# A change to a kernel

A Trainium2 kernel in Tile for eight cores. Each change is traced through the code before it is run; then its result is given, and at the end why.

## The inputs

From the reference program:

~~~python
kernel_name = 'mk_decoder_postln_d1_seqx_r2_d1cd95'
~~~

The reference program's inputs, by name, type and shape, before any split over the cores:

~~~text
x: bfloat16 [4, 1024, 512]
ctx_1024: bfloat16 [4, 1024, 512]
L0_attn_wq: bfloat16 [512, 1024]
L0_attn_wk: bfloat16 [512, 1024]
L0_attn_wv: bfloat16 [512, 1024]
L0_attn_wo: bfloat16 [1024, 512]
L0_attn_rel_emb: bfloat16 [32, 16]
L0_xattn_Wq: bfloat16 [512, 512]
L0_xattn_bq: bfloat16 [512]
L0_xattn_Wk: bfloat16 [512, 512]
L0_xattn_bk: bfloat16 [512]
L0_xattn_Wv: bfloat16 [512, 512]
L0_xattn_bv: bfloat16 [512]
L0_xattn_Er: bfloat16 [1024, 32]
L0_ffn_Wg: bfloat16 [512, 16]
L0_ffn_bg: bfloat16 [16]
L0_ffn_w1: bfloat16 [16, 512, 512]
L0_ffn_b1: bfloat16 [16, 1]
L0_ffn_w2: bfloat16 [16, 512, 512]
L0_ffn_b2: bfloat16 [16, 1]
L0_ffn_w3: bfloat16 [16, 512, 512]
L0_ffn_b3: bfloat16 [16, 1]
~~~

## The kernel

This version passes the check below. Parts that the changes do not touch are left out, as marked.

~~~python
import concourse.bass as bass
from concourse import mybir
from concourse.libnrt import (
    TRN2_NUM_CORES_PER_NODE,
    PhysicalAddress,
    get_dma_mask_from_physical,
    logical_to_physical_core_id,
)
AF = mybir.ActivationFunctionType
ALU = mybir.AluOpType
AX = mybir.AxisListType
BF = mybir.dt.bfloat16
F32 = mybir.dt.float32
ET = mybir.EngineType
PSUM = bass.MemoryType.PSUM
# ... lines 16 to 21 stand in the diff
        "x": (b, None, None),
        "ctx_1024": (b, None, None),
        "L0_attn_wq": (None, "hbm"),
        "L0_attn_wk": (None, "hbm"),
        "L0_attn_wv": (None, "hbm"),
        "L0_attn_rel_emb": (None, "hbm"),
        "L0_xattn_Wq": ("hbm", None),
        "L0_xattn_Wk": ("hbm", None),
        "L0_xattn_Wv": ("hbm", None),
# ... lines 31 to 42 left out
def pair_plan(node_odd):
    phys = [
        logical_to_physical_core_id(i, node_odd, trn_type="TRN2")
        for i in range(TRN2_NUM_CORES_PER_NODE)
    ]
    plan = {}
    for lg, ps in enumerate(phys):
        taken, writes = 0, []
        for to in (lg - lg % 2, lg - lg % 2 + 1):
            free = get_dma_mask_from_physical(ps, phys[to]) & ~taken
            mine = [e for e in range(ENGINES) if free >> e & 1][: ENGINES // 2]
            mask = sum(1 << e for e in mine)
            taken |= mask
            writes.append((phys[to], mask))
        plan[ps] = (lg % 2, writes)
# ... lines 58 to 75 left out
    t = np.zeros((32, 1024), np.float32)
    t[b, np.arange(1024)] += 1.0
    t[15, :] -= 1.0
    return t
def kernel(tc, ins, outs):
    nc = tc.nc
    out = outs[0]
    x_d = ins["x"]
    c_d = ins["ctx_1024"]
# ... lines 85 to 90 stand in the diff
    import contextlib
    es = contextlib.ExitStack()
    with es:
        def pool(name, bufs=1, **kw):
            mine = contextlib.ExitStack()
            p = mine.enter_context(tc.tile_pool(name=name, bufs=bufs, **kw))
            closers[id(p)] = mine
            return p
        closers = {}
        def release(p):
            closers.pop(id(p)).close()
        keep = pool("keep")
        psum = pool("psum", space=PSUM)
        cpool = pool("consts")
        apool = pool("attn")
        def sc_tile(name="sc"):
            return psum.tile([128, 2, 512], F32, tag="sc", bufs=2, name=name)
        def mm_tile(dt=F32, name="mm"):
# ... lines 109 to 122 stand in the diff
            for arm in tc.SwitchCoreId([ET.Pool], n=n_arms):
                rank, writes = plans[arm.node_id_4 & 1][arm.pa.phys]
                transfers = []
                for phys, mask in writes:
                    pa = PhysicalAddress.from_phys(phys)
                    transfers.append(
                        bass.RemoteDMATransfer(
                            dma_engine_mask=mask,
                            srcs=[src],
                            dsts=[bass.Dst(slot_of(rank), rid=pa.rid, pnc=pa.pnc, write_sem=stream.sems[sem].sem)],
                            alu_op=bass.HOSTGEN_ALU_COPY,
                        )
                    )
                stream.remote_dma_fused(transfers)
            stream.wait_inc(stream.sems[sem], ENGINES, acquire=[dst])
        ident = cpool.tile([128, 128], BF, name="ident")
        nc.gpsimd.memset(ident[:], 1.0)
        nc.gpsimd.affine_select(
            out=ident[:], in_=ident[:], pattern=[[-1, 128]], compare_op=ALU.is_equal,
            fill=0.0, base=0, channel_multiplier=1,
        )
        flip = cpool.tile([128, 128], BF, name="flip")
        nc.gpsimd.memset(flip[:], 1.0)
        nc.gpsimd.affine_select(
            out=flip[:], in_=flip[:], pattern=[[1, 128]], compare_op=ALU.is_equal,
# ... lines 148 to 157 left out
        early = pool("early")
        xb = apool.tile([128, 8, 512], BF, name="xb")
        nc.sync.dma_start(out=xb[:, 0:4, :], in_=x_d[0][0:512, :].rearrange("(n p) d -> p n d", p=128))
        nc.scalar.dma_start(out=xb[:, 4:8, :], in_=x_d[0][512:1024, :].rearrange("(n p) d -> p n d", p=128))
        def load_rows(t, src, eng):
            eng.dma_start(out=t[:], in_=src.rearrange("(n p) d -> p n d", p=128))
        wk = early.tile([128, 4, 512], BF, name="wk")
        wq = early.tile([128, 4, 512], BF, name="wq")
        wv = early.tile([128, 4, 512], BF, name="wv")
        load_rows(wk, ins["L0_attn_wk"][:, :], nc.sync)
        load_rows(wq, ins["L0_attn_wq"][:, :], nc.scalar)
        load_rows(wv, ins["L0_attn_wv"][:, :], nc.sync)
        rel = early.tile([32, 8], BF, name="rel")
        nc.scalar.dma_start(out=rel[:], in_=ins["L0_attn_rel_emb"][:, :])
        oh_tab = nc.inline_tensor(onehot_np(), name="bucket_onehot")
        cb = early.tile([128, 8, 512], BF, name="cb")
        load_rows(cb, c_d[0], nc.sync)
        xw = {}
        for nm in ("Wk", "Wv", "Wq"):
            xw[nm] = early.tile([128, 2, 512], BF, name=f"raw{nm}")
            load_rows(xw[nm], ins[f"L0_xattn_{nm}"][:, :], nc.scalar)
        er = early.tile([128, 8, 32], BF, name="er")
        nc.scalar.dma_start(out=er[:], in_=ins["L0_xattn_Er"][:, :].rearrange("(n p) d -> p n d", p=128))
        bq = apool.tile([128, 2], BF, name="bq")
        bk = apool.tile([128, 2], BF, name="bk")
        bv = apool.tile([128, 256], BF, name="bv")
        with nc.allow_non_contiguous_dma(reason="tiny bias loads"):
            nc.scalar.dma_start(out=bq[:], in_=ins["L0_xattn_bq"][:].rearrange("(n p) -> p n", p=128))
            nc.scalar.dma_start(out=bk[:], in_=ins["L0_xattn_bk"][:].rearrange("(n p) -> p n", p=128))
        nc.scalar.dma_start(out=bv[:], in_=ins["L0_xattn_bv"][:].unsqueeze(0).broadcast_to([128, 256]))
        wo = apool.tile([128, 8, 512], BF, name="wo")
        load_rows(wo, ins["L0_attn_wo"][:, :], nc.sync)
        bqf = apool.tile([128, 2], F32, name="bqf")
        bkf = apool.tile([128, 2], F32, name="bkf")
        nc.vector.tensor_copy(bqf[:], bq[:])
        nc.vector.tensor_copy(bkf[:], bk[:])
        wg = keep.tile([128, 4, 8], BF, name="wg")
        nc.scalar.dma_start(out=wg[:], in_=ins["L0_ffn_Wg"][:, :].rearrange("(n p) e -> p n e", p=128))
        wgr = keep.tile([128, 4, 8, 16], BF, name="wgr")
        nc.gpsimd.tensor_copy(wgr[:], wg[:].unsqueeze(3).broadcast_to([128, 4, 8, 16]))
        bgr = keep.tile([128, 1], BF, name="bgr")
        nc.scalar.dma_start(
            out=bgr[:], in_=ins["L0_ffn_bg"][:].unsqueeze(1).broadcast_to([8, 16]).unsqueeze(2)
        )
        bgf = keep.tile([128, 1], F32, name="bgf")
        nc.gpsimd.tensor_copy(bgf[:], bgr[:])
        bb = keep.tile([128, 3, 8], BF, name="bb")
        for i, nm in enumerate(("b1", "b2", "b3")):
            nc.scalar.dma_start(out=bb[:, i, :], in_=ins[f"L0_ffn_{nm}"][:, 0].unsqueeze(0).broadcast_to([128, 8]))
        bbf = keep.tile([128, 3, 8], F32, name="bbf")
        nc.gpsimd.tensor_copy(bbf[:], bb[:])
        def transpose_block_row(dst, src, nblk, perm=None):
            ps = mm_tile(BF, "tr")
# ... lines 211 to 225 stand in the diff
        tps = sc_tile()
        for i in range(2):
            nc.tensor.matmul(tps[0:8, i, :], lhsT=rel[:, :], rhs=ohb[:, i * 512 : (i + 1) * 512], start=True, stop=True)
        nc.scalar.activation(tb_sb[:], tps[0:8, :, :].rearrange("p a b -> p (a b)"), AF.Exp)
        tb_d = nc.dram_tensor("tb_d", [8, 1024], BF)
        nc.sync.dma_start(out=tb_d[:, :], in_=tb_sb[:])
        T = apool.tile([128, 8, 768], BF, name="T")
        nc.sync.dma_start(
# ... lines 234 to 241 stand in the diff
        vf = apool.tile([128, 3, 8, 66], BF, name="vf")
        nc.gpsimd.memset(va[:, :, :, 64:66], 1.0)
        def proj_T(dst, w, hp, c):
            ps = mm_tile()
# ... lines 246 to 272 stand in the diff
                        lhsT=kT[64 * r : 64 * r + 64, hp, J * 128 : (J + 1) * 128],
# ... lines 274 to 280 stand in the diff
                if n:
                    off = 512 * c - 128 * J + 512
                    nc.vector.tensor_tensor(
                        out=P[:, :, 0:n], in0=P[:, :, 0:n], in1=T[:, 2 * hp : 2 * hp + 2, off : off + n], op=ALU.mult
                    )
                for r in range(2):
                    h = 2 * hp + r
                    V = vf[:, J - 5, h, 0:65] if far else va[:, J, h, 0:65]
                    for qb in range(4):
                        nc.tensor.matmul(
# ... lines 291 to 348 stand in the diff
                    ps[:, 0:256], lhsT=cT[:, db, tb * 128 : (tb + 1) * 128], rhs=wT["Wv"][:, db, :],
                    start=(db == 0), stop=(db == 3),
                )
            nc.vector.tensor_tensor(
# ... lines 353 to 408 stand in the diff
            nc.gpsimd.affine_select(
# ... lines 410 to 426 stand in the diff
                        sc[:, t, s:512], lhsT=k2T[r : r + 32, hb, J * 128 : (J + 1) * 128],
                        rhs=q2T[r : r + 32, hb, c * 512 + s : (c + 1) * 512], start=True, stop=True,
                        tile_position=(r, 0),
                    )
# ... lines 431 to 440 stand in the diff
                        nc.tensor.matmul(
# ... lines 442 to 483 stand in the diff
                nc.tensor.matmul(
                    g_ps[:, i, :], lhsT=wgr[:, db, :, :].rearrange("p e t -> p (e t)"), rhs=x2T[:, db, i * 512 : (i + 1) * 512],
                    start=(db == 0), stop=(db == 3),
                )
        L = mpool.tile([128, 1024], F32, tag="ta", name="L")
        nc.vector.tensor_scalar(
            out=L[:], in0=g_ps[:].rearrange("p a b -> p (a b)"), scalar1=bgf[:], scalar2=None, op0=ALU.add
        )
        mx = mpool.tile([128, 1], F32, name="mx")
        mn = mpool.tile([128, 1], F32, name="mn")
        nmx = mpool.tile([128, 1], F32, name="nmx")
        ssum = mpool.tile([128, 1], F32, name="ssum")
        nc.vector.tensor_reduce(mx[:], L[:], axis=AX.X, op=ALU.max)
        nc.vector.tensor_reduce(mn[:], L[:], axis=AX.X, op=ALU.min)
        nc.vector.tensor_scalar(out=nmx[:], in0=mx[:], scalar1=-1.0, scalar2=None, op0=ALU.mult)
        pe_ = mpool.tile([128, 1024], F32, tag="tb", name="pe_")
        nc.scalar.activation(pe_[:], L[:], AF.Exp, bias=nmx[:], accum_out=ssum[:])
        rsum = mpool.tile([128, 1], F32, name="rsum")
        nc.vector.reciprocal(rsum[:], ssum[:])
        val = mpool.tile([128, 1024], BF, name="val")
# ... lines 504 to 515 left out
            out=tri[:], in_=blk[:], pattern=[[1, 128]], compare_op=ALU.is_gt, fill=0.0, base=0, channel_multiplier=-1
        )
        one = cpool.tile([128, 1], BF, name="one")
        nc.gpsimd.memset(one[:], 1.0)
        t_ps = mm_tile()
        nc.tensor.matmul(t_ps[:, 0:1], lhsT=tri[:], rhs=one[:], start=True, stop=True)
        tix = cpool.tile([128, 1], F32, name="tix")
        nc.vector.tensor_copy(tix[:], t_ps[:, 0:1])
        lo = mn
# ... lines 525 to 531 stand in the diff
            )
            cnt = mpool.tile([128, 1], F32, name=f"cnt{rnd}")
            nc.vector.tensor_scalar(
                out=junk[:], in0=L[:], scalar1=thr[:], scalar2=0.0, op0=ALU.is_ge, op1=ALU.add, accum_out=cnt[:]
            )
            ge = mpool.tile([128, 1], BF, name=f"ge{rnd}")
            nc.vector.tensor_scalar(out=ge[:], in0=cnt[:], scalar1=128.0, scalar2=None, op0=ALU.is_ge)
            n_ps = mm_tile()
            nc.tensor.matmul(n_ps[:, 0:1], lhsT=blk[:], rhs=ge[:], start=True, stop=True)
            num = mpool.tile([128, 1], F32, name=f"num{rnd}")
            nc.vector.tensor_scalar(
                out=num[:], in0=n_ps[:, 0:1], scalar1=-1.0, scalar2=0.0, op0=ALU.add, op1=ALU.max
            )
            lo2 = mpool.tile([128, 1], F32, name=f"lo{rnd}")
            nc.vector.scalar_tensor_tensor(
                out=lo2[:], in0=num[:], scalar=step[:], in1=lo[:], op0=ALU.mult, op1=ALU.add
            )
            step2 = mpool.tile([128, 1], F32, name=f"step{rnd}")
            nc.vector.tensor_scalar(out=step2[:], in0=step[:], scalar1=1.0 / 16, scalar2=None, op0=ALU.mult)
            lo, step = lo2, step2
        mask = mpool.tile([128, 1024], BF, name="mask")
        nc.vector.tensor_scalar(out=mask[:], in0=L[:], scalar1=lo[:], scalar2=None, op0=ALU.is_ge)
        onesr = mpool.tile([128, 1024], BF, name="onesr")
        nc.gpsimd.memset(onesr[:], 1.0)
        cum = mpool.tile([128, 1024], F32, tag="tc", name="cum")
        nc.vector.tensor_tensor_scan(cum[:], onesr[:], mask[:], 0.0, ALU.mult, ALU.add)
        rk = mpool.tile([128, 1024], BF, name="rk")
        nc.vector.tensor_tensor(out=rk[:], in0=cum[:], in1=mask[:], op=ALU.mult)
        rk_d = nc.dram_tensor("rk_d", [8, 1024], BF)
        nc.sync.dma_start(out=rk_d[:, :], in_=rk[0:128:16, :])
        rkb = mpool.tile([128, 8, 1024], BF, name="rkb")
        for i, hh in enumerate((other, half)):
            nc.sync.dma_start(
                out=rkb[:, :, i * 512 : (i + 1) * 512],
                in_=rk_d[:, bass.ds(hh * 512, 512)].unsqueeze(0).broadcast_to([128, 8, 512]),
            )
        rkT = mpool.tile([128, 8, 8], F32, name="rkT")
        valT = mpool.tile([128, 8, 8], BF, name="valT")
        for src, dst in ((rk, rkT), (val, valT)):
            ps = mm_tile(BF, "tr")
            for tb in range(8):
                nc.tensor.transpose(ps[:, tb * 128 : (tb + 1) * 128], src[:, tb * 128 : (tb + 1) * 128], ident[:])
            nc.vector.tensor_copy(dst[:], ps[:, 0:1024].rearrange("p (t e c) -> p t e c", t=8, c=16)[:, :, :, 0])
        oh = mpool.tile([128, 8, 8, 128], BF, name="oh")
        for tb in range(8):
            for e in range(8):
                nc.vector.tensor_scalar(
                    out=oh[:, tb, e, :], in0=iota_b[:], scalar1=rkT[:, tb, e : e + 1], scalar2=None, op0=ALU.is_equal
                )
        vs_ps = mm_tile()
        for e in range(8):
            for tb in range(8):
                nc.tensor.matmul(
                    vs_ps[:, e : e + 1], lhsT=oh[:, tb, e, :], rhs=valT[:, tb, e : e + 1], start=(tb == 0), stop=(tb == 7)
# ... lines 586 to 592 stand in the diff
                ps = mm_tile()
                for tb in range(8):
                    nc.tensor.matmul(
                        ps[:], lhsT=x2[:, tb, db * 128 : (db + 1) * 128],
                        rhs=oh[:, tb, 4 * eg : 4 * eg + 4, :].rearrange("p e s -> p (e s)"),
                        start=(tb == 0), stop=(tb == 7),
                    )
                nc.any.tensor_copy(tokT[:, db, :], ps[:])
            for ee in range(4):
                e = 4 * eg + ee
                cur = tokT[:, :, ee * 128 : (ee + 1) * 128]
                for li, nm in enumerate(("w1", "w2")):
                    ps = mm_tile()
                    for ob in range(4):
                        for db in range(4):
                            nc.tensor.matmul(
                                ps[:, ob * 128 : (ob + 1) * 128], lhsT=wts[nm, e][:, db, ob * 128 : (ob + 1) * 128],
                                rhs=cur[:, db, :], start=(db == 0), stop=(db == 3),
                            )
                    hT = mpool.tile([128, 4, 128], BF, tag=f"h{li}", bufs=3, name="hT")
                    nc.scalar.activation(
                        hT[:].rearrange("p a b -> p (a b)"), ps[:], AF.Relu, bias=bbf[:, li, e : e + 1]
                    )
                    cur = hT
# ... lines 617 to 628 stand in the diff
            for e in range(8):
                nc.tensor.matmul(
                    ps, lhsT=ohT[:, e, sb * 128 : (sb + 1) * 128], rhs=h3[:, e, :], start=(e == 0), stop=(stop and e == 7)
                )
        for sb in range(4):
# ... lines 634 to 656 stand in the diff
        release(keep)
~~~

## The check

Each version is built for the chip and then run in the instruction-level simulator with its race detector on. The run must end, and the outputs must be finite and agree with the reference within bounds. A version can fail by a data race, a semaphore race, a deadlock, NaN or inf, wrong values, a read of memory that it has not written, or a refusal by the build. The simulator fills memory that was never written with NaN and refuses most reads of bytes that still belong to an earlier tile. Tile gives a tile its slot at its first write; tiles of one tag take their slots in the order in which the code first writes them, while other ready work may be reordered; a deadlock over slots is found when the kernel is built.

## Change 1, to the kernel above

~~~diff
--- before.py
+++ after.py
@@ -16,6 +16,7 @@
 CORES = 8
 ENGINES = 16
 EPS = 1e-5
+WSLOTS = 11
 def input_shard_spec():
     b = ("core_a", "core_b")
     return {
@@ -85,6 +86,9 @@
     pid_sp = nc.sync.partition_id()
     half = pid_sp % 2
     other = (pid_sp + 1) % 2
+    phys_of = [
+        [logical_to_physical_core_id(i, o, trn_type="TRN2") for i in range(TRN2_NUM_CORES_PER_NODE)] for o in range(2)
+    ]
     plan0, plan1 = pair_plan(0), pair_plan(1)
     n_arms = TRN2_NUM_CORES_PER_NODE if plan0 == plan1 else 4 * TRN2_NUM_CORES_PER_NODE
     plans = (plan0, plan1)
@@ -109,14 +113,14 @@
             return psum.tile([128, 512 if dt == F32 else 1024], dt, tag="mm", bufs=2, name=name)
         actx = [apool.tile([128, 8, 512], BF, name=f"actx{c}") for c in range(2)]
         o2all = [keep.tile([128, 2, 4, 256], BF, name=f"o2all{c}") for c in range(2)]
-        rbuf = keep.tile([128, 2, 4, 512], BF, name="rbuf")
-        final = nc.dram_tensor("final", [8, 4, 128, 512], BF)
         chips = [list(range(CORES))]
-        stream = es.enter_context(
+        coll = contextlib.ExitStack()
+        stream = coll.enter_context(
             tc.collective(
                 replica_groups=chips,
-                shared_outs=[actx[0][:], actx[1][:], o2all[0][:], o2all[1][:], rbuf[:], final[:]],
-                sems=6,
+                shared_outs=[actx[0][:], actx[1][:], o2all[0][:], o2all[1][:]],
+                sems=4,
+                alternate_barrier_sems=True,
             )
         )
         def pair_gather(src, dst, slot_of, sem):
@@ -211,15 +215,15 @@
             for b in range(nblk):
                 nc.tensor.transpose(ps[:, b * 128 : (b + 1) * 128], src[:, b * 128 : (b + 1) * 128], (perm or ident)[:])
             nc.any.tensor_copy(dst, ps[:, 0 : nblk * 128].rearrange("p (b f) -> p b f", f=128))
-        def layernorm(dst, ps):
+        def layernorm(dst, src):
             st = keep.tile([128, 6], F32, name="ln_st", bufs=4)
             mv = keep.tile([128, 2], F32, name="ln_mv", bufs=4)
             rs = keep.tile([128, 1], F32, name="ln_rs", bufs=4)
-            nc.vector.bn_stats(st[:], ps)
+            nc.vector.bn_stats(st[:], src)
             nc.vector.bn_aggr(mv[:], st[:])
-            nc.vector.tensor_scalar(out=rs[:], in0=mv[:, 1:2], scalar1=EPS, scalar2=None, op0=ALU.add)
+            nc.gpsimd.tensor_scalar(out=rs[:], in0=mv[:, 1:2], scalar1=EPS, scalar2=None, op0=ALU.add)
             nc.gpsimd.tensor_tensor(out=rs[:], in0=rs[:], in1=mhalf[:], op=ALU.pow)
-            nc.vector.tensor_scalar(out=dst, in0=ps, scalar1=mv[:, 0:1], scalar2=rs[:], op0=ALU.subtract, op1=ALU.mult)
+            nc.vector.tensor_scalar(out=dst, in0=src, scalar1=mv[:, 0:1], scalar2=rs[:], op0=ALU.subtract, op1=ALU.mult)
         ohb = early.tile([32, 1024], BF, name="ohb")
         nc.gpsimd.dma_start(out=ohb[:], in_=oh_tab[:, :])
         tb_sb = early.tile([8, 1024], BF, name="tb_sb")
@@ -234,8 +238,6 @@
             out=T[:], in_=bass.AP(tensor=tb_d[:, :].tensor, offset=0, ap=[[1, 128], [1024, 8], [1, 768]])
         )
         xT = early.tile([128, 4, 1024], BF, name="xT")
-        for tb in range(8):
-            transpose_block_row(xT[:, :, tb * 128 : (tb + 1) * 128], xb[:, tb, :], 4, flip)
         qT = apool.tile([128, 4, 1024], BF, name="qT")
         kT = apool.tile([128, 4, 1024], BF, name="kT")
         va = apool.tile([128, 8, 8, 66], BF, name="va")
@@ -246,27 +248,32 @@
             step = -1 if dst is qT else 1
             for db in range(4):
                 nc.tensor.matmul(
-                    ps[:], lhsT=w[:, db, hp * 128 : (hp + 1) * 128], rhs=xT[:, db, c * 512 : (c + 1) * 512].rearrange("p (b f) -> p b f", f=128)[:, :, ::step],
+                    ps[:], lhsT=w[:, db, hp * 128 : (hp + 1) * 128],
+                    rhs=xT[:, db, c * 512 : (c + 1) * 512].rearrange("p (b f) -> p b f", f=128)[:, :, ::step],
                     start=(db == 0), stop=(db == 3),
                 )
-            nc.any.tensor_copy(dst[:, hp, c * 512 : (c + 1) * 512], ps[:])
+            nc.vector.tensor_copy(dst[:, hp, c * 512 : (c + 1) * 512], ps[:])
         def proj_v(tb):
             ps = mm_tile()
             for db in range(4):
                 nc.tensor.matmul(
                     ps[:], lhsT=xT[:, db, tb * 128 : (tb + 1) * 128], rhs=wv[:, db, :], start=(db == 0), stop=(db == 3)
                 )
-            nc.any.tensor_copy(va[:, tb, :, 0:64], ps[:].rearrange("p (h d) -> p h d", d=64))
+            nc.vector.tensor_copy(va[:, tb, :, 0:64], ps[:].rearrange("p (h d) -> p h d", d=64))
             if tb >= 5:
                 nc.gpsimd.tensor_tensor(
                     out=vf[:, tb - 5, :, :], in0=va[:, tb, :, :], in1=T[:, :, 0:1].broadcast_to([128, 8, 66]), op=ALU.mult
                 )
         recs = keep.tile([128, 128], F32, name="recs")
         cown = [apool.tile([128, 4, 512], BF, name=f"cown{c}") for c in range(2)]
-        def self_attn(c, hp):
-            acc = [psum.tile([128, 4, 66], F32, tag="acc", bufs=2, name=f"acc{r}") for r in range(2)]
-            for J in range(8):
-                sc = sc_tile()
+        scale2 = 32.0 ** -0.5
+        class SelfBlock:
+            def __init__(self, c, hp):
+                self.c, self.hp, self.steps = c, hp, 8
+                self.sc, self.acc = {}, None
+            def scores(self, J):
+                c, hp = self.c, self.hp
+                sc = self.sc[J] = sc_tile()
                 for r in range(2):
                     nc.tensor.matmul(
                         sc[:, r, :],
@@ -274,7 +281,12 @@
                         rhs=qT[64 * r : 64 * r + 64, hp, c * 512 : (c + 1) * 512],
                         start=True, stop=True,
                     )
-                P = apool.tile([128, 2, 512], BF, tag="P", bufs=4, name="P")
+            def finish(self, J):
+                c, hp = self.c, self.hp
+                if J == 0:
+                    self.acc = [psum.tile([128, 4, 66], F32, tag="acc", bufs=2, name=f"acc{r}") for r in range(2)]
+                acc, sc = self.acc, self.sc.pop(J)
+                P = apool.tile([128, 2, 512], BF, tag="P", bufs=3, name="P")
                 nc.scalar.activation(P[:], sc[:], AF.Exp)
                 far = J >= 4 * c + 5
                 n = 0 if far else max(0, min(4, J + 2 - 4 * c)) * 128
@@ -291,58 +303,51 @@
                             acc[r][:, qb, 0:65], lhsT=P[:, r, qb * 128 : (qb + 1) * 128], rhs=V,
                             start=(J == 0 and qb == 0), stop=(J == 7), skip_group_check=True,
                         )
-            cn = apool.tile([128, 4, 128], BF, tag="cn", bufs=2, name="cn")
-            for r in range(2):
-                k = ((c * 4 + hp) * 2 + r) * 4
-                nc.vector.reciprocal(recs[:, k : k + 4].unsqueeze(2), acc[r][:, :, 64:65])
-                nc.vector.tensor_tensor(
-                    out=cn[:, :, 64 * r : 64 * r + 64], in0=acc[r][:, :, 0:64],
-                    in1=recs[:, k : k + 4].unsqueeze(2).broadcast_to([128, 4, 64]), op=ALU.mult,
-                )
-            ps = mm_tile(BF, "tr")
-            for qb in range(4):
-                nc.tensor.transpose(ps[:, qb * 128 : (qb + 1) * 128], cn[:, qb, :], ident[:])
-            nc.vector.tensor_copy(cown[c][:, hp, :], ps[:, 0:512])
-        for hp in range(4):
-            for cc_ in range(2):
-                proj_T(kT, wk, hp, cc_)
-            proj_T(qT, wq, hp, 0)
-            if hp == 0:
-                for tb in range(8):
-                    proj_v(tb)
-            self_attn(0, hp)
-        pair_gather(cown[0][:], actx[0][:], lambda r: actx[0][:, 4 * r : 4 * r + 4, :], 0)
+            def close(self):
+                c, hp, acc = self.c, self.hp, self.acc
+                cn = apool.tile([128, 4, 128], BF, tag="cn", bufs=2, name="cn")
+                for r in range(2):
+                    k = ((c * 4 + hp) * 2 + r) * 4
+                    nc.vector.reciprocal(recs[:, k : k + 4].unsqueeze(2), acc[r][:, :, 64:65])
+                    nc.vector.tensor_tensor(
+                        out=cn[:, :, 64 * r : 64 * r + 64], in0=acc[r][:, :, 0:64],
+                        in1=recs[:, k : k + 4].unsqueeze(2).broadcast_to([128, 4, 64]), op=ALU.mult,
+                    )
+                ps = mm_tile(BF, "tr")
+                for qb in range(4):
+                    nc.tensor.transpose(ps[:, qb * 128 : (qb + 1) * 128], cn[:, qb, :], ident[:])
+                nc.vector.tensor_copy(cown[c][:, hp, :], ps[:, 0:512])
+                if hp == 3:
+                    pair_gather(cown[c][:], actx[c][:], lambda r: actx[c][:, 4 * r : 4 * r + 4, :], c)
         cT = early.tile([128, 4, 1024], BF, name="cT")
         wT = {nm: apool.tile([128, 4, 256], BF, name=f"T{nm}") for nm in xw}
-        for nm in ("Wk", "Wv", "Wq"):
-            for eb in range(2):
-                transpose_block_row(wT[nm][:, :, eb * 128 : (eb + 1) * 128], xw[nm][:, eb, :], 4)
-        for tb in range(8):
-            transpose_block_row(cT[:, :, tb * 128 : (tb + 1) * 128], cb[:, tb, :], 4)
         er4 = early.tile([128, 8, 4, 32], BF, name="er4")
         nc.gpsimd.tensor_copy(er4[:], er[:].unsqueeze(2).broadcast_to([128, 8, 4, 32]))
         erT = apool.tile([128, 1024], BF, name="erT")
-        for g in range(2):
-            transpose_block_row(
-                erT[:, g * 512 : (g + 1) * 512].rearrange("p (b f) -> p b f", f=128),
-                er4[:, 4 * g : 4 * g + 4, :, :].rearrange("p a b c -> p (a b c)"), 4,
-            )
         k2T = apool.tile([128, 2, 1024], BF, name="k2T")
         q2T = apool.tile([128, 2, 1024], BF, name="q2T")
         v2 = apool.tile([128, 8, 8, 34], BF, name="v2")
         nc.gpsimd.memset(v2[:, :, :, 32:34], 1.0)
-        for hb in range(2):
-            for c in range(2):
-                ps = mm_tile()
-                for db in range(4):
-                    nc.tensor.matmul(
-                        ps[:], lhsT=wT["Wk"][:, db, hb * 128 : (hb + 1) * 128], rhs=cT[:, db, c * 512 : (c + 1) * 512],
-                        start=(db == 0), stop=(db == 3),
-                    )
-                nc.vector.tensor_scalar(
-                    out=k2T[:, hb, c * 512 : (c + 1) * 512], in0=ps[:], scalar1=bkf[:, hb : hb + 1], scalar2=None, op0=ALU.add
-                )
-        for tb in range(8):
+        def u_wT(nm, eb):
+            transpose_block_row(wT[nm][:, :, eb * 128 : (eb + 1) * 128], xw[nm][:, eb, :], 4)
+        def u_cT(tb):
+            transpose_block_row(cT[:, :, tb * 128 : (tb + 1) * 128], cb[:, tb, :], 4)
+        def u_erT(g):
+            transpose_block_row(
+                erT[:, g * 512 : (g + 1) * 512].rearrange("p (b f) -> p b f", f=128),
+                er4[:, 4 * g : 4 * g + 4, :, :].rearrange("p a b c -> p (a b c)"), 4,
+            )
+        def u_k2(hb, c):
+            ps = mm_tile()
+            for db in range(4):
+                nc.tensor.matmul(
+                    ps[:], lhsT=wT["Wk"][:, db, hb * 128 : (hb + 1) * 128], rhs=cT[:, db, c * 512 : (c + 1) * 512],
+                    start=(db == 0), stop=(db == 3),
+                )
+            nc.vector.tensor_scalar(
+                out=k2T[:, hb, c * 512 : (c + 1) * 512], in0=ps[:], scalar1=bkf[:, hb : hb + 1], scalar2=None, op0=ALU.add
+            )
+        def u_v2(tb):
             ps = mm_tile()
             for db in range(4):
                 nc.tensor.matmul(
@@ -353,56 +358,55 @@
                 out=v2[:, tb, :, 0:32], in0=ps[:, 0:256].rearrange("p (h d) -> p h d", d=32),
                 in1=bv[:].rearrange("p (h d) -> p h d", d=32), op=ALU.add,
             )
-        for hp in range(4):
-            proj_T(qT, wq, hp, 1)
-        release(early)
-        xpool = pool("cross", reuse_waits="tile")
-        for hp in range(4):
-            self_attn(1, hp)
-        pair_gather(cown[1][:], actx[1][:], lambda r: actx[1][:, 4 * r : 4 * r + 4, :], 1)
         x1 = keep.tile([128, 8, 512], BF, name="x1")
-        qer_d = {}
+        x1T = {}
+        def u_wo(tb):
+            c, qb = tb // 4, tb % 4
+            ps = mm_tile()
+            for ib in range(8):
+                nc.tensor.matmul(
+                    ps[:], lhsT=actx[c][:, ib, qb * 128 : (qb + 1) * 128], rhs=wo[:, ib, :], start=(ib == 0), stop=(ib == 7)
+                )
+            y = keep.tile([128, 512], F32, name="y", bufs=2)
+            nc.vector.tensor_tensor(out=y[:], in0=ps[:], in1=xb[:, tb, :], op=ALU.add)
+            layernorm(x1[:, tb, :], y[:])
+        def u_x1T(tb):
+            c, qb = tb // 4, tb % 4
+            if qb == 0:
+                x1T[c] = apool.tile([128, 4, 512], BF, tag="x1T", name="x1T")
+            transpose_block_row(x1T[c][:, :, qb * 128 : (qb + 1) * 128], x1[:, tb, :], 4)
+        def u_q2(hb, c):
+            ps = mm_tile()
+            for db in range(4):
+                nc.tensor.matmul(
+                    ps[:], lhsT=wT["Wq"][:, db, hb * 128 : (hb + 1) * 128], rhs=x1T[c][:, db, :],
+                    start=(db == 0), stop=(db == 3),
+                )
+            nc.vector.tensor_scalar(
+                out=q2T[:, hb, c * 512 : (c + 1) * 512], in0=ps[:], scalar1=bqf[:, hb : hb + 1], scalar2=None, op0=ALU.add
+            )
         relsb = {}
-        def post_attn(c):
-            x1T = apool.tile([128, 4, 512], BF, tag="x1T", name="x1T")
-            for qb in range(4):
-                tb = 4 * c + qb
-                ps = mm_tile()
-                nc.tensor.matmul(ps[:], lhsT=ident[:], rhs=xb[:, tb, :], start=True, stop=False)
-                for ib in range(8):
-                    nc.tensor.matmul(
-                        ps[:], lhsT=actx[c][:, ib, qb * 128 : (qb + 1) * 128], rhs=wo[:, ib, :], start=False, stop=(ib == 7)
-                    )
-                layernorm(x1[:, tb, :], ps[:])
-                transpose_block_row(x1T[:, :, qb * 128 : (qb + 1) * 128], x1[:, tb, :], 4)
-            for hb in range(2):
-                ps = mm_tile()
-                for db in range(4):
-                    nc.tensor.matmul(
-                        ps[:], lhsT=wT["Wq"][:, db, hb * 128 : (hb + 1) * 128], rhs=x1T[:, db, :],
-                        start=(db == 0), stop=(db == 3),
-                    )
-                nc.vector.tensor_scalar(
-                    out=q2T[:, hb, c * 512 : (c + 1) * 512], in0=ps[:], scalar1=bqf[:, hb : hb + 1], scalar2=None, op0=ALU.add
-                )
-        def rel_scores(hp, I):
+        xp = []
+        def u_rel(hp, I):
+            xpool = xp[0]
             W = 128 * (I + 1)
             l0 = 1024 - W
             hb = hp // 2
             qe = xpool.tile([128, 2, 1024], BF, tag="qe", bufs=2, name="qe")
             for k in range(0, W, 512):
                 n = min(512, W - k)
-                ps = sc_tile()
+                pss = [mm_tile() for t in range(2)]
                 for t in range(2):
                     r = 32 * (2 * (hp % 2) + t)
                     nc.tensor.matmul(
-                        ps[:, t, 0:n], lhsT=q2T[r : r + 32, hb, I * 128 : (I + 1) * 128],
+                        pss[t][:, 0:n], lhsT=q2T[r : r + 32, hb, I * 128 : (I + 1) * 128],
                         rhs=erT[r : r + 32, l0 + k : l0 + k + n], start=True, stop=True, tile_position=(r, 0),
                     )
-                nc.vector.tensor_copy(qe[:, :, k : k + n], ps[:, :, 0:n])
+                nc.vector.tensor_copy(qe[:, 0, k : k + n], pss[0][:, 0:n])
+                nc.any.tensor_copy(qe[:, 1, k : k + n], pss[1][:, 0:n])
             d = nc.dram_tensor(f"qer_{hp}_{I}", [2, 128, W], BF)
             nc.sync.dma_start(out=d[:, :, :].rearrange("t p w -> p t w"), in_=qe[:, :, 0:W])
-            rl = xpool.tile([128, 2, W], BF, tag=f"rl{I % 4}", bufs=2, name="rl")
+            rl = relsb[hp, I] = xpool.tile([128, 2, W], BF, tag=f"rl{I}", bufs=3 if I < 4 else 2, name="rl")
             nc.sync.dma_start(
                 out=rl[:], in_=bass.AP(tensor=d[:, :, :].tensor, offset=127, ap=[[W - 1, 128], [128 * W, 2], [1, W]])
             )
@@ -410,17 +414,16 @@
                 out=rl[:, :, W - 128 : W], in_=rl[:, :, W - 128 : W], pattern=[[0, 2], [-1, 128]],
                 compare_op=ALU.is_ge, fill=-1e30, base=0, channel_multiplier=1,
             )
-            return rl
         o2own = [keep.tile([128, 4, 256], BF, name=f"o2own{c}") for c in range(2)]
-        scale2 = 32.0 ** -0.5
-        def cross_attn(c, hp):
-            hb = hp // 2
-            rl = [rel_scores(hp, 4 * c + qb) for qb in range(4)]
-            acc = psum.tile([128, 2, 4, 34], F32, tag="acc", bufs=2, name="acc2")
-            last = 4 * c + 3
-            for J in range(last + 1):
+        class CrossBlock:
+            def __init__(self, c, hp):
+                self.c, self.hp, self.steps = c, hp, 4 * c + 4
+                self.sc, self.acc = {}, None
+            def scores(self, J):
+                c, hp = self.c, self.hp
+                hb = hp // 2
                 s = max(0, 128 * J - 512 * c)
-                sc = sc_tile()
+                sc = self.sc[J] = sc_tile()
                 for t in range(2):
                     r = 32 * (2 * (hp % 2) + t)
                     nc.tensor.matmul(
@@ -431,10 +434,16 @@
                 for t in range(2):
                     for qb in range(s // 128, 4):
                         nc.tensor.matmul(
-                            sc[:, t, qb * 128 : (qb + 1) * 128], lhsT=rl[qb][:, t, J * 128 : (J + 1) * 128],
+                            sc[:, t, qb * 128 : (qb + 1) * 128], lhsT=relsb[hp, 4 * c + qb][:, t, J * 128 : (J + 1) * 128],
                             rhs=ident[:], start=False, stop=True, skip_group_check=True,
                         )
-                P = apool.tile([128, 2, 512], BF, tag="P", bufs=4, name="P")
+            def finish(self, J):
+                c, hp = self.c, self.hp
+                if J == 0:
+                    self.acc = psum.tile([128, 2, 4, 34], F32, tag="acc", bufs=2, name="acc2")
+                acc, sc = self.acc, self.sc.pop(J)
+                s = max(0, 128 * J - 512 * c)
+                P = apool.tile([128, 2, 512], BF, tag="P", bufs=3, name="P")
                 nc.scalar.activation(P[:, :, s:512], sc[:, :, s:512], AF.Exp, scale=scale2)
                 for t in range(2):
                     for qb in range(s // 128, 4):
@@ -442,42 +451,108 @@
                             acc[:, t, qb, 0:33], lhsT=P[:, t, qb * 128 : (qb + 1) * 128], rhs=v2[:, J, 2 * hp + t, 0:33],
                             start=(J == 0 and qb == 0 and t == 0), stop=(J == 4 * c + qb), skip_group_check=True,
                         )
-            k = 64 + (c * 4 + hp) * 8
-            rec = recs[:, k : k + 8].rearrange("p (t q) -> p t q", t=2)
-            nc.vector.reciprocal(rec.unsqueeze(3), acc[:, :, :, 32:33])
-            for t in range(2):
-                e0 = (2 * hp + t) * 32
-                nc.vector.tensor_tensor(
-                    out=o2own[c][:, :, e0 : e0 + 32], in0=acc[:, t, :, 0:32],
-                    in1=rec[:, t, :].unsqueeze(2).broadcast_to([128, 4, 32]), op=ALU.mult,
-                )
-        for c in range(2):
-            post_attn(c)
-            for hp in range(4):
-                cross_attn(c, hp)
-            pair_gather(o2own[c][:], o2all[c][:], lambda r: o2all[c][:, r, :, :], 2 + c)
+            def close(self):
+                c, hp, acc = self.c, self.hp, self.acc
+                k = 64 + (c * 4 + hp) * 8
+                rec = recs[:, k : k + 8].rearrange("p (t q) -> p t q", t=2)
+                nc.vector.reciprocal(rec.unsqueeze(3), acc[:, :, :, 32:33])
+                for t in range(2):
+                    e0 = (2 * hp + t) * 32
+                    nc.vector.tensor_tensor(
+                        out=o2own[c][:, :, e0 : e0 + 32], in0=acc[:, t, :, 0:32],
+                        in1=rec[:, t, :].unsqueeze(2).broadcast_to([128, 4, 32]), op=ALU.mult,
+                    )
+                if hp == 3:
+                    pair_gather(o2own[c][:], o2all[c][:], lambda r: o2all[c][:, r, :, :], 2 + c)
+        x2 = keep.tile([128, 8, 512], BF, name="x2")
+        x2T = keep.tile([128, 4, 1024], BF, name="x2T")
+        def u_x2(tb):
+            c, qb = tb // 4, tb % 4
+            y = keep.tile([128, 512], F32, name="y", bufs=2)
+            nc.vector.tensor_tensor(
+                out=y[:].rearrange("p (r e) -> p r e", r=2), in0=x1[:, tb, :].rearrange("p (r e) -> p r e", r=2),
+                in1=o2all[c][:, :, qb, :], op=ALU.add,
+            )
+            layernorm(x2[:, tb, :], y[:])
+        def u_x2T(tb):
+            transpose_block_row(x2T[:, :, tb * 128 : (tb + 1) * 128], x2[:, tb, :], 4)
+        def u_swap():
+            release(early)
+            xp.append(pool("cross", reuse_waits="tile"))
+        blocks = [SelfBlock(c, hp) for c in range(2) for hp in range(4)]
+        blocks += [CrossBlock(c, hp) for c in range(2) for hp in range(4)]
+        steps = [(b, J) for b in blocks for J in range(b.steps)]
+        units = {}
+        def plan_units(first, last, todo):
+            n = last - first
+            for i, u in enumerate(todo):
+                units.setdefault(first + i * n // len(todo), []).append(u)
+        for J in range(6):
+            plan_units(J, J + 1, [(proj_v, J + 2)])
+        for hp in range(3):
+            plan_units(8 * hp, 8 * hp + 6, [(proj_T, kT, wk, hp + 1, 0), (proj_T, kT, wk, hp + 1, 1), (proj_T, qT, wq, hp + 1, 0)])
+        ctx_units = [(u_wT, "Wk", 0), (u_wT, "Wk", 1)] + [(u_cT, tb) for tb in range(8)]
+        ctx_units += [(u_k2, hb, c) for hb in range(2) for c in range(2)]
+        ctx_units += [(u_wT, "Wv", 0), (u_wT, "Wv", 1)] + [(u_v2, tb) for tb in range(8)]
+        ctx_units += [(u_erT, 0), (u_erT, 1), (u_wT, "Wq", 0), (u_wT, "Wq", 1)]
+        plan_units(8, 28, [(proj_T, qT, wq, hp, 1) for hp in range(4)])
+        plan_units(10, 36, ctx_units)
+        plan_units(36, 37, [(u_swap,)])
+        post = lambda c: [u for i in range(5) for u in ([(u_wo, 4 * c + i)] if i < 4 else []) + ([(u_x1T, 4 * c + i - 1)] if i else [])] + [(u_q2, hb, c) for hb in range(2)]
+        plan_units(38, 50, post(0))
+        rel_units = lambda c, hp: [(u_rel, hp, 4 * c + qb) for qb in range(4)]
+        plan_units(50, 62, rel_units(0, 0) + rel_units(0, 1) + rel_units(0, 2))
+        plan_units(64, 66, rel_units(0, 3))
+        plan_units(68, 76, post(1))
+        plan_units(76, 78, rel_units(1, 0))
+        plan_units(78, 84, rel_units(1, 1))
+        plan_units(86, 94, rel_units(1, 2))
+        plan_units(94, 102, rel_units(1, 3))
+        post2 = [u for i in range(5) for u in ([(u_x2, i)] if i < 4 else []) + ([(u_x2T, i - 1)] if i else [])]
+        plan_units(96, 110, post2)
+        for tb in range(8):
+            transpose_block_row(xT[:, :, tb * 128 : (tb + 1) * 128], xb[:, tb, :], 4, flip)
+        proj_T(kT, wk, 0, 0)
+        proj_T(qT, wq, 0, 0)
+        proj_T(kT, wk, 0, 1)
+        proj_v(0)
+        proj_v(1)
+        for b, J in steps[:2]:
+            b.scores(J)
+        for i, (b, J) in enumerate(steps):
+            b.finish(J)
+            if J == b.steps - 1:
+                b.close()
+            for fn, *args in units.pop(i, ()):
+                fn(*args)
+            if i + 2 < len(steps):
+                b2, J2 = steps[i + 2]
+                b2.scores(J2)
+        assert not units
+        coll.close()
+        xpool = xp[0]
         release(xpool)
         release(apool)
         mpool = pool("moe", reuse_waits="tile")
-        x2 = keep.tile([128, 8, 512], BF, name="x2")
-        x2T = mpool.tile([128, 4, 1024], BF, tag="t8", name="x2T")
-        for tb in range(8):
-            c, qb = tb // 4, tb % 4
-            y = mpool.tile([128, 512], F32, tag="y", bufs=2, name="y")
-            nc.vector.tensor_tensor(
-                out=y[:].rearrange("p (r e) -> p r e", r=2), in0=x1[:, tb, :].rearrange("p (r e) -> p r e", r=2),
-                in1=o2all[c][:, :, qb, :], op=ALU.add,
-            )
-            layernorm(x2[:, tb, :], y[:])
-            transpose_block_row(x2T[:, :, tb * 128 : (tb + 1) * 128], x2[:, tb, :], 4)
+        rbuf = mpool.tile([128, 4, 512], BF, name="rbuf")
+        final = mpool.tile([128, 8, 4, 512], BF, name="final")
+        stream = es.enter_context(
+            tc.collective(replica_groups=chips, shared_outs=[rbuf[:], final[:]], sems=5, alternate_barrier_sems=True)
+        )
+        for tb in range(4, 8):
+            u_x2(tb)
+            u_x2T(tb)
         x2own = mpool.tile([128, 4, 512], BF, name="x2own")
         nc.sync.dma_start(out=x2own[:], in_=x2[:, bass.ds(half * 4, 4), :])
         wts = {}
-        for e in range(8):
-            for nm in ("w1", "w2", "w3"):
-                t = mpool.tile([128, 4, 512], BF, tag="wts", bufs=16, name=nm)
-                nc.sync.dma_start(out=t[:], in_=ins[f"L0_ffn_{nm}"][e].rearrange("(n p) o -> p n o", p=128))
-                wts[nm, e] = t
+        wlist = [(nm, e) for e in range(8) for nm in ("w1", "w2", "w3")]
+        def load_weights(n):
+            for _ in range(n):
+                if wlist:
+                    nm, e = wlist.pop(0)
+                    t = wts[nm, e] = mpool.tile([128, 4, 512], BF, tag="wts", bufs=WSLOTS, name=nm)
+                    nc.sync.dma_start(out=t[:], in_=ins[f"L0_ffn_{nm}"][e].rearrange("(n p) o -> p n o", p=128))
+        load_weights(WSLOTS)
         g_ps = sc_tile()
         for i in range(2):
             for db in range(4):
@@ -525,7 +600,7 @@
         step = mpool.tile([128, 1], F32, name="step")
         nc.vector.tensor_scalar(out=step[:], in0=mx[:], scalar1=mn[:], scalar2=1.0 / 16, op0=ALU.subtract, op1=ALU.mult)
         junk = mpool.tile([128, 1024], BF, name="junk")
-        for rnd in range(7):
+        for rnd in range(6):
             thr = mpool.tile([128, 1], F32, name=f"thr{rnd}")
             nc.vector.scalar_tensor_tensor(
                 out=thr[:], in0=tix[:], scalar=step[:], in1=lo[:], op0=ALU.mult, op1=ALU.add
@@ -586,7 +661,7 @@
                 )
         vs = mpool.tile([128, 8], F32, name="vs")
         nc.vector.tensor_copy(vs[:], vs_ps[:, 0:8])
-        h3 = mpool.tile([128, 8, 512], BF, tag="t8", name="h3")
+        h3 = mpool.tile([128, 8, 512], BF, name="h3")
         for eg in range(2):
             tokT = mpool.tile([128, 4, 512], BF, tag="tokT", bufs=2, name="tokT")
             for db in range(4):
@@ -617,12 +692,49 @@
                 ps = mm_tile()
                 for ob in range(4):
                     nc.tensor.matmul(ps[:], lhsT=cur[:, ob, :], rhs=wts["w3", e][:, ob, :], start=(ob == 0), stop=(ob == 3))
+                load_weights(3)
                 nc.vector.tensor_scalar(
                     out=h3[:, e, :], in0=ps[:], scalar1=bbf[:, 2, e : e + 1], scalar2=vs[:, e : e + 1], op0=ALU.add, op1=ALU.mult
                 )
         ohT = rkb
         for e in range(8):
             nc.vector.tensor_scalar(out=ohT[:, e, :], in0=rkb[:, e, :], scalar1=iota_p[:], scalar2=None, op0=ALU.is_equal)
+        def send_partner(src, dst, sem):
+            for arm in tc.SwitchCoreId([ET.Pool], n=n_arms):
+                rank, writes = plans[arm.node_id_4 & 1][arm.pa.phys]
+                phys = writes[1 - rank][0]
+                pa = PhysicalAddress.from_phys(phys)
+                mask = get_dma_mask_from_physical(arm.pa.phys, phys)
+                n_eng[0] = bin(mask).count("1")
+                stream.remote_dma_fused(
+                    [
+                        bass.RemoteDMATransfer(
+                            dma_engine_mask=mask, srcs=[src],
+                            dsts=[bass.Dst(dst, rid=pa.rid, pnc=pa.pnc, write_sem=stream.sems[sem].sem)],
+                            alu_op=bass.HOSTGEN_ALU_COPY,
+                        )
+                    ]
+                )
+            stream.wait_inc(stream.sems[sem], n_eng[0], acquire=[dst])
+        n_eng = [0]
+        def send_rank0(src, sb):
+            for arm in tc.SwitchCoreId([ET.Pool], n=n_arms):
+                me = arm.logical % CORES
+                phys = phys_of[arm.node_id_4 & 1][arm.logical - me]
+                pa = PhysicalAddress.from_phys(phys)
+                mask = get_dma_mask_from_physical(arm.pa.phys, phys)
+                mask = sum(1 << b for b in [b for b in range(ENGINES) if mask >> b & 1][:8])
+                stream.remote_dma_fused(
+                    [
+                        bass.RemoteDMATransfer(
+                            dma_engine_mask=mask, srcs=[src],
+                            dsts=[bass.Dst(final[:, me, sb, :], rid=pa.rid, pnc=pa.pnc, write_sem=stream.sems[1 + sb].sem)],
+                            alu_op=bass.HOSTGEN_ALU_COPY,
+                        )
+                    ]
+                )
+                if me == 0:
+                    stream.wait_inc(stream.sems[1 + sb], 8 * CORES, acquire=[final[:, :, sb, :]])
         pbuf = mpool.tile([128, 4, 512], BF, tag="ta", name="pbuf")
         obuf = mpool.tile([128, 4, 512], BF, tag="tb", name="obuf")
         def scatter(ps, sb, stop):
@@ -634,23 +746,17 @@
             ps = mm_tile()
             scatter(ps[:], sb, True)
             nc.any.tensor_copy(pbuf[:, sb, :], ps[:])
-        pair_gather(pbuf[:], rbuf[:], lambda r: rbuf[:, r, :, :], 4)
-        rother = mpool.tile([128, 4, 512], BF, tag="tc", name="rother")
-        nc.sync.dma_start(out=rother[:], in_=rbuf[:, bass.ds(other, 1), :, :].rearrange("p a b c -> p (a b) c"))
+        send_partner(pbuf[:], rbuf[:], 0)
         for sb in range(4):
             ps = mm_tile()
             scatter(ps[:], 4 + sb, False)
             nc.tensor.matmul(ps[:], lhsT=ident[:], rhs=x2own[:, sb, :], start=False, stop=False)
-            nc.tensor.matmul(ps[:], lhsT=ident[:], rhs=rother[:, sb, :], start=False, stop=True)
+            nc.tensor.matmul(ps[:], lhsT=ident[:], rhs=rbuf[:, sb, :], start=False, stop=True)
             layernorm(obuf[:, sb, :], ps[:])
-        inc = stream.remote_dma_broadcast_einops(
-            final[:], obuf[:], remote_sem=stream.sems[5], repeat="R p q f -> S R q p f"
-        )
-        stream.wait_inc(stream.sems[5], inc, acquire=[final[:]])
-        nc.sync.dma_start(
-            out=out[:, :, :].flatten().rearrange("(a f) -> a f", f=2048),
-            in_=final[:, :, :, :].flatten().rearrange("(a f) -> a f", f=2048),
-        )
+            send_rank0(obuf[:, sb, :], sb)
+            nc.sync.dma_start(
+                out=out[:, :, :].rearrange("b (h q p) f -> p (b h) q f", h=2, p=128)[:, :, sb, :], in_=final[:, :, sb, :]
+            )
         release(mpool)
         release(cpool)
         release(psum)
~~~

### Trace

1. The hunks in order.
 - `WSLOTS = 11`; `phys_of` lists physical cores per node parity.
 - `rbuf` leaves `keep`. `final` stops being a DRAM tensor. The first collective gets 4 semaphores and its own stack `coll`.
 - `layernorm`: the EPS add moves to `nc.gpsimd`; `src` may be SBUF.
 - The x transposes move later; projection copies go to `nc.vector`.
 - Self and cross attention become blocks with `scores`, `finish`, `close`; tags `sc`, `acc`, `P` (bufs 3), `mm`.
 - Context, Wo, q2, rel and x2 work become units, placed by `plan_units`; `rl{I}` has 3 or 2 bufs.
 - `x2T` goes to `keep`; `rbuf` and an SBUF `final` go to `mpool`; a second collective has 5 semaphores.
 - Weights load through 11 slots; the search runs 6 rounds; `h3` is untagged.
 - `send_partner` and `send_rank0` replace the gather and the broadcast; `out` is written once per `sb` from `final`.

2. Can a score outrun its projection? Self steps are 0 to 63, and `scores(i+2)` is written at step i after its units. For head pair 1, the three `proj_T` units run at steps 0, 2 and 4; the first score, step 8, is written at 6. The c=1 queries come at 8, 13, 18 and 23; the first use is written at 30. `proj_v(J + 2)` at step J precedes `finish(J+2)`; `vf` for J=5 is made at step 3. This closes.

3. Does `u_swap` free `early` too soon? It is at step 36. `ctx_units` has 28 entries over 10 to 36; the last lands at 10 + 27*26//28 = 35. The last `proj_T` is at 23. No `early` tile is touched after 35. The first `u_rel` is at 50, so `xp[0]` exists. Closed.

4. Cross steps: c=0 takes 64 to 79, c=1 takes 80 to 111. `post(0)` runs at 38 to 48, after the gather in `close` at step 31. The first rel units start at 50; block (0,0)'s first score is written at 62. `post(1)` ends at 75, rel (1,0) at 77, and step 80's score is written at 78 after that step's units. Rel (1,3) ends at 100; step 104 is written at 102. `u_x2(0..3)` starts at 96, after the c=0 gather at 79. Closed.

5. Can a slot deadlock? `rl3` has 3 bufs and four c=0 tiles. The fourth is in the units of step 65, while the last reader of the first, `scores` for step 67, is written just after those units. Does that reader need the fourth tile? It reads `relsb[0, 3]`, and its `sc` slot is freed by `finish` of step 65, already written. Other ready work may be reordered past the waiting load, so the slot comes free. For I ≥ 4 with 2 bufs, rel (1,2) starts at 86 and the last reader of hp 0 is written at 85; rel (1,3) starts at 94 against 93. `pss` holds two `mm` tiles and there are two slots. No cycle.

6. PSUM: `sc` is 2×2 banks, `mm` 2 and `acc` 2, making 8. Each accumulator is closed before the next block's `finish(0)` starts another. In `u_wo` and `u_x2` at most one vector input is in PSUM, which the Trainium skill's PSUM page requires. The GpSimd `tensor_scalar` reads `mv` and writes `rs`, both SBUF, so its bar from PSUM is not touched.

7. Space in the cross phase, bytes per partition. Visible `keep`, padded, is about 43168. `apool` is about 114784. Cross: `qe` 8192, `rl0..3` 15360, `rl4..7` 26624, total 50176. The sum is 208128. The Trainium skill's SBUF page gives about 208 KiB usable, 212992; 4864 are left for small padding and constants (four 256-byte matrices and a few more).

8. Space in the MoE phase. `rbuf` 4096, `final` 32768, `x2own` 4096, weights 45056, `ta`/`tb`/`tc` 12288, five 2048 tiles 10240, `rkb` 16384, `oh` 16384, `rkT` and `valT` 384, `h3` 8192, `tokT` 8192, `h0`/`h1` 6144: 164224. About 43 small tiles add 1376. With `keep` the sum is 208768, leaving 4224 for constants of roughly 1.5 to 2 KiB. It fits, though a twelfth weight slot would not; some constants are in left-out lines.

9. Weights: the first 11 are experts 0 to 2 and w1, w2 of expert 3. After expert 0's w3 matmuls, `load_weights(3)` adds w3 of 3 and w1, w2 of 4. Every key exists before its use, and each refill takes slots whose readers are already written. Closed.

10. Six rounds resolve the gate range to 1/16^6, about 6e-8 of it, near fp32 spacing. No wrong selection follows.

11. `send_partner`: `pbuf` holds the partner's tokens, since `rkb` puts `other` first. The partner's buffer lands in `rbuf`, and the wait acquires `rbuf[:]` before the matmuls. `n_eng[0]` keeps the last arm's mask count; the mask function is not printed, so equal counts over arms cannot be checked.

12. `send_rank0`: every core targets `phys_of[...][arm.logical - me]`, which is logical core 0 of its group of eight. It writes `final[:, me, sb, :]` there and increments `sems[1 + sb]` with up to 8 engines. Core 0 waits for `8 * CORES` = 64, met if every mask has at least 8 bits, which is not printed. On core 0 all eight slices then precede the read, and each `sb` has its own semaphore. The `out` view "p (b h) q f" matches `me` = 2b + h.

13. Who writes `final` on cores 1 to 7? The only write is the `Dst(final[:, me, sb, :], rid=pa.rid, pnc=pa.pnc, ...)`, and its `phys` is always core 0's. The old `remote_dma_broadcast_einops` that filled every core's copy is gone, and so is the wait all cores met: the new one is under `if me == 0:`. Yet `nc.sync.dma_start(out=out..., in_=final[:, :, sb, :])` stands outside the switch, so every core runs it.

14. What do those bytes hold on core 1? `final` is in `mpool`, opened after `release(xpool)` and `release(apool)`, so its 32768 bytes lie over released attention tiles or over memory never written. Could listing it in `shared_outs` fill it? The printed lines show only a registration; no memset or local write of `final` appears. The DMA therefore reads bytes that still belong to an earlier tile, or NaN fill. Even if only core 0's output were compared, the check refuses the read itself.

15. Second collective: `coll.close()` precedes the release of `apool`, which holds `actx`, and barrier semaphores alternate. Whether entry holds partners back until `rbuf` is free is builder behaviour, not printed.

16. Ranking: the schedule, slots and space close. The fault met on every schedule is the read of `final` on seven cores that nothing writes. Doubt remains over whether the builder's shared registration counts as a write and whether those cores' outputs matter; the unseen masks are weaker doubts. The forecast is a refused read of unwritten or stale memory.

Verdict before the run: it reads memory that it has not written, or goes out of bounds (chance of passing: 42 in 100).

### Result

The version read memory that it had not written, or went out of bounds.

~~~text
concourse.bass_interp.WorkerFailure: Worker process crashed during simulation: 5 (exit code 1), 6 (exit code 1)
Worker 5 raised RuntimeError: Attempt to read data for sbuf tensor final_3734 (id: 298) accessed memory that's potentially conflicting with
- actx0_108 (line 114, id: 6)
- actx1_109 (line 114, id: 7)
- xb_133 (line 163, id: 16)
- bq_154 (line 185, 
~~~

## Trying a fix

Steps 13 and 14 found it: workers 5 and 6 read `final_3734` (id 298) over bytes of `actx0_108`, `actx1_109` and `xb_133`; the message is cut after `bq_154`. The output DMA must run only where `me == 0`, behind that arm's count.

~~~diff
--- before.py
+++ after.py
@@ -736,4 +736,8 @@
                 if me == 0:
                     stream.wait_inc(stream.sems[1 + sb], 8 * CORES, acquire=[final[:, :, sb, :]])
+                    nc.gpsimd.dma_start(
+                        out=out[:, :, :].rearrange("b (h q p) f -> p (b h) q f", h=2, p=128)[:, :, sb, :],
+                        in_=final[:, :, sb, :],
+                    )
         pbuf = mpool.tile([128, 4, 512], BF, tag="ta", name="pbuf")
         obuf = mpool.tile([128, 4, 512], BF, tag="tb", name="obuf")
@@ -755,7 +759,4 @@
             layernorm(obuf[:, sb, :], ps[:])
             send_rank0(obuf[:, sb, :], sb)
-            nc.sync.dma_start(
-                out=out[:, :, :].rearrange("b (h q p) f -> p (b h) q f", h=2, p=128)[:, :, sb, :], in_=final[:, :, sb, :]
-            )
         release(mpool)
         release(cpool)
~~~

Only core 0 now reads `final`, inside the arm that announces 64, so the DMA waits for all eight slices. It is issued from GpSimd because the switch covers only Pool. Peers send without needing core 0's output, so no cycle forms, and no space is added. The main risk is that the check compares `out` on cores 1 to 7, which stays unwritten there; a mask with fewer than 8 bits would leave 64 unreached. Chance of passing: 60 in 100.

The patched version passed the check.

The run confirms that with the DMA under `me == 0` no refused read remains, and that 64 is reached in the simulator; it was not run on a chip. The patch cures the fault. It does add some ordering on core 0: a DMA's wait is held by the queue that issues it, so Pool now waits for each `sb`'s 64 before the store, and its work after that store, the next `sb`'s send included, stands behind that wait. No peer needs that later work to send its own slices, so no cycle forms. It gives up the write of `out` on cores 1 to 7 and the sync queue for this store. One reading goes too far: "workers 5 and 6 read" the listed bytes, but the printed error is worker 5's; worker 6 shows only its exit code.

## Why change 1 failed

The check's rule on bytes of an earlier tile decides the case. Before the change, `remote_dma_broadcast_einops` filled `final` on every core, and every core waited on `sems[5]` before its output DMA. A wait on a count brings no bytes to a core that nobody writes: `wait_inc` makes later accesses of the acquired buffer wait. On a chip (not run) the seven cores would likely copy stale bytes to `out`.

The trace in hindsight. The forecast of the failing version was right, by the real cause. Step 13 decided it, with "every core runs it", and step 14 predicted the overlap with released attention tiles. One number is slightly low: step 7's "about 114784" for `apool` omits the four bias tiles `bq`, `bk`, `bqf`, `bkf`; the printed tiles, padded, sum to 114912, leaving 4736 rather than 4864, and the step still fits. Steps 11, 12 and 15 left the mask counts and the second collective's entry open. The patched version keeps those lines and passes in the simulator, which says nothing of a chip. The deadlock and space doubts of steps 5, 7 and 8 are settled for the build in the same way. Step 16's doubt over the other cores' outputs is settled for this check: it passes although they no longer write `out`. Its doubt over the shared registration is settled by the message for the simulator's check of this read: there, listing `final` in `shared_outs` did not count as a write.

To carry over. When a broadcast to every core is replaced by sends to one rank, check that each local read of the destination is confined to that rank as well, or that the other ranks fill the destination by another write first; a wait on the count does not fill the buffer elsewhere.
